# A change to a kernel

A Trainium2 kernel in raw Bass. Each change is traced through the code before it is run; then its result is given, and at the end why.

## The inputs

From the reference program:

~~~python
kernel_name = 'mk_conv_attn_hybrid_d2_conv_nchw256_r4_57004c'
~~~

The reference program's inputs, by name, type and shape:

~~~text
x: float32 [8, 64, 56, 56]
L0_conv_weight: float32 [64, 576]
L1_attn_Wq: float32 [64, 64]
L1_attn_bq: float32 [64]
L1_attn_Wk: float32 [64, 64]
L1_attn_bk: float32 [64]
L1_attn_Wv: float32 [64, 64]
L1_attn_bv: float32 [64]
L1_ffn_gate_w: float32 [64, 16]
L1_ffn_gate_b: float32 [16]
L1_ffn_w1: float32 [16, 64, 128]
L1_ffn_w2: float32 [16, 64, 128]
L1_ffn_w3: float32 [16, 128, 64]
~~~

## The kernel

This version passes the check below. Parts that the changes do not touch are left out, as marked.

~~~python
import concourse.bass as bass
from concourse import mybir
from contextlib import ExitStack
f32 = mybir.dt.float32
f32r = mybir.dt.float32r
i32 = mybir.dt.int32
u32 = mybir.dt.uint32
ALU = mybir.AluOpType
ACT = mybir.ActivationFunctionType
AX = mybir.AxisListType
BATCHES, CHANNELS, SIDE = 8, 64, 56
TOKENS = SIDE * SIDE
ROWS = 8
CHUNK = ROWS * SIDE
CHUNKS = TOKENS // CHUNK
ALL = BATCHES * CHUNKS
TILE = 112
PER = CHUNK // TILE
TILES = TOKENS // TILE
PAD = SIDE + 2
TAPS = 9
EXPERTS, HIDDEN, TOP = 16, 128, 2
SLOTS = 128
SORTED_MOST = TOP * TOKENS // SLOTS + EXPERTS - 1
SLICE = -(-SORTED_MOST // CHUNKS)
PAIRS = SLICE // 2
# ... lines 27 to 30 left out
FX_PARTS = ((0, 3), (3, PAIRS))
OCOLS = CHANNELS + 1
GN_EPS, LN_EPS = 1e-5, 1e-5
ONE = 1
# ... lines 35 to 46 stand in the diff
EXPERT_STEPS_ALONE = sorted(
    (at + 4 * g, order, name, g) for g in range(PAIRS) for at, order, name in
# ... lines 49 to 55 stand in the diff
class Link:
    def __init__(self, engine, sem, start):
        self.engine, self.sem, self.start, self.count = engine, sem, start, 0
    def __call__(self, instruction, apart=False):
# ... lines 60 to 62 left out
class At:
    def __init__(self, u, c):
        self.u, self.c, self.static = u, c, isinstance(c, int)
        self.n = CHUNKS * u + c
        self.attends = 0 <= u < BATCHES
        self.ahead = self.attends and not (u == BATCHES - 1 and self.static and c == CHUNKS - 1)
        self.next_u = u + 1 if self.static and c == CHUNKS - 1 else u
        self.next_c = 0 if self.static and c == CHUNKS - 1 else c + 1
    def index(self, stage):
        first = CHUNKS * self.u - LAG[stage] + (self.c if self.static else 1)
        last = first if self.static else first + CHUNKS - 3
        if last < 0:
            return 0
        if first >= ALL:
            return ALL
        return CHUNKS * self.u - LAG[stage] + self.c
    def active(self, stage):
        if stage == "held":
            return self.attends
        if stage == "stats":
            return 0 <= self.u + 2 < BATCHES
        first = CHUNKS * self.u - LAG[stage] + (self.c if self.static else 1)
        return 0 <= first < ALL
    def batch(self, stage):
        return (CHUNKS * self.u - LAG[stage] + (self.c if self.static else 1)) // CHUNKS
    def pair_count(self):
        return LAST_PAIRS if self.static and self.chunk("experts") == CHUNKS - 1 else PAIRS
    def pairs_before(self):
        index = self.index("experts")
        if isinstance(index, int):
            return index // CHUNKS * ALL_PAIRS + index % CHUNKS * PAIRS
        return self.batch("experts") * ALL_PAIRS + self.chunk("experts") * PAIRS
    def chunk(self, stage):
        return self.index(stage) - CHUNKS * self.batch(stage)
# ... lines 97 to 105 left out
def build(nc, x, conv_w, wq, bq, wk, bk, wv, bv, gate_w, gate_b, w1, w2, w3, out):
# ... lines 107 to 114 left out
    with ctx:
        def sb(name, shape, dt=f32):
            return ctx.enter_context(nc.sbuf_tensor(name, shape, dt))
        def pb(name, shape, dt=f32):
            return ctx.enter_context(nc.psum_tensor(name, shape, dt))
        ident = sb("ident", [128, 128])
        pair_mean = sb("pair_mean", [128, 128])
        before = sb("before", [TILE, TILE])
# ... lines 123 to 127 left out
        tile_f = sb("tile_f", [TILE, SORTED_TILES])
        not_first = sb("not_first", [TILE, EXPERTS * TILES])
        raw_w = sb("raw_w", [128, TAPS * CHANNELS])
        raw_a = sb("raw_a", [CHANNELS, 3, CHANNELS])
# ... lines 132 to 141 stand in the diff
        gate_s = sb("gate_s", [128, EXPERTS])
        gate_bb = sb("gate_bb", [TILE, EXPERTS])
        x_st = sb("x_st", [128, CHUNK])
        gn_stats = sb("gn_stats", [128, CHUNKS, 6])
        gn_mv = sb("gn_mv", [128, 2])
        gn_mean, gn_d, gn_q, gn_e, gn_var, gn_rstd, gn_bias = [
            sb(f"gn_{n}", [128, 1]) for n in ("mean", "d", "q", "e", "var", "rstd", "bias")]
# ... lines 149 to 152 left out
        x_conv = sb("x_conv", [128, CHUNK])
        tok = sb("tok", [TILE, TILES, CHANNELS])
        tok_held = sb("tok_held", [TILE, PER, CHANNELS])
        ln_s = sb("ln_s", [TILE, 4, PER])
        ln2_s = sb("ln2_s", [TILE, 4, PER])
        ln_c = sb("ln_c", [TILE, PER, CHANNELS])
        ln2_c = sb("ln2_c", [TILE, PER, CHANNELS])
# ... lines 160 to 172 stand in the diff
        xn2_now = sb("xn2_now", [TILE, PER, 128])
        xn2T = sb("xn2T", [128, CHUNK])
        logit = sb("logit", [TILE, PER, EXPERTS])
# ... lines 176 to 180 left out
        gates = sb("gates", [TILE, 4, 2, TILES])
# ... lines 182 to 208 left out
        first_st = sb("first_st", [128, 2 * CHUNK])
        spare = (first_st[:], w3s[:].rearrange("p e c -> p (e c)"),
                 fx[:].rearrange("p t a c -> p (t a c)"))
        first_image = [at[:, half * CHUNK:(half + 1) * CHUNK] for at in spare for half in range(2)] + [x_st[:]]
# ... lines 213 to 216 left out
        out_s = sb("out_s", [CHANNELS, CHUNK])
        ps_s = [pb(f"ps_s{i}", [128, 512]) for i in range(2)]
        ps_m = [pb(f"ps_m{i}", [128, 512]) for i in range(2)]
        ps_o = pb("ps_o", [128, 512])
        ps_x = pb("ps_x", [128, 512])
        ps_y = pb("ps_y", [128, 512])
        ps_z = pb("ps_z", [128, 512])
        started = ctx.enter_context(nc.semaphore("started"))
        names = """weights_in w12_in w_twice wt_done wt_ready w_link aug_link aug_ready qk_prod_done qk_hi_ready qk_ready consts pool_chain
# ... lines 226 to 229 left out
            qa_ready max_done max_red maxneg_ready shiftT_done shift_ready s_done p_ready pv_done
            z_ready outp_done o_link o_used t_out_dma
            ln2_link r_var r_rstd r_xn_ready r_t_done r_t_ready logit_done r_link gates_link logit_used gate_d_ready gate_e_ready
            gate_ready picks_ready total_done total_ready rank_done rank_ready rt_link slots_ready experts_ready
            slot_to_ready row_ready held scattered fx_a_in fx_b_in fx_t_done fx_hi_ready fx_lo_ready h_done th_ready f_link hid_ready ht_done
# ... lines 235 to 238 left out
        def cols(c):
            return bass.ds(c * CHUNK, CHUNK)
# ... lines 241 to 249 left out
        def _(sp):
            sp.wait_ge(started, 1)
            for half in range(2):
                for c in range(CHUNKS):
                    sp.dma_start(first_image[c][64 * half:64 * half + 64, :], x_v[0, :, c * CHUNK:(c + 1) * CHUNK])\
                        .then_inc(s["image_in"], 16)
            for half in range(2):
# ... lines 257 to 263 stand in the diff
            sp.dma_start(gate_s[0:CHANNELS, :], gate_w).then_inc(s["weights_in"], 16)
            def load_halo(b, c, first, rows, count):
                wait_apart(sp, s["xconv_ready"], ONE + count)
                for half in range(2):
                    sp.dma_start(xh[64 * half:64 * half + 64, rows, :].rearrange("p h w -> p (h w)"),
                                 x_v[b, :, bass.ds(first * SIDE, (rows.stop - rows.start) * SIDE)])\
                        .then_inc(s["xh_in"], 16)
            def load_slice(at, part):
                nxt = At(at.next_u, at.next_c) if at.static else None
                active, b, c, count = (at.active("experts"), at.batch("experts"), at.chunk("experts") + 1, PAIRS) \
                    if nxt is None else \
                    (nxt.active("experts"), nxt.batch("experts"), nxt.chunk("experts"), nxt.pair_count())
                first, last = FX_PARTS[part]
                if active and first < count:
                    if part == 0:
                        wait_apart(sp, s["scattered"], ZEROS + (b + 1) * (16 * TOP * TILES))
                    if at.active("experts"):
                        wait_apart(sp, s["fx_t_done"], ONE + at.pairs_before() + min(last, at.pair_count()))
                    last = min(last, count)
                    for twice in range(2):
                        sp.dma_start(fx[:, 2 * first:2 * last, twice, :],
                                     sorted_x[b % 2][bass.ds((c * SLICE + 2 * first) * SLOTS, 2 * (last - first) * SLOTS)]
                                     .rearrange("(t p) c -> p t c", p=SLOTS)).then_inc((s["fx_a_in"], s["fx_b_in"])[part], 16)
            def store_out(at):
                k = at.index("combine")
                wait_apart(sp, s["out_ready"], ONE + k + 1)
                sp.dma_start(out_v[at.batch("combine"), :, cols(at.chunk("combine"))], out_s[:]).then_inc(s["stored"], 16)
            def body(at, following=None):
                if at.active("stats") and at.u > -2:
                    n = at.n + 2 * CHUNKS
                    wait_apart(sp, s["stats_done"], ONE + n)
                    for half in range(2):
                        sp.dma_start(x_st[64 * half:64 * half + 64, :], x_v[at.u + 2, :, cols(at.c)])\
                            .then_inc(s["x_st_in"], 16)
                if at.active("combine"):
                    k = at.index("combine")
# ... lines 300 to 318 left out
                if at.active("pre") and following is not None:
                    b, c, rows = following
# ... lines 321 to 327 left out
                if at.active("experts"):
                    many = 2 * at.pair_count()
                    wait_apart(sp, s["fy_ready"], ONE + at.pairs_before() + at.pair_count())
                    if at.batch("experts") >= 2:
                        wait_apart(sp, s["gathered"], ZEROS + (at.batch("experts") - 1) * (16 * TOP * TILES))
# ... lines 333 to 348 left out
        def _(pool):
# ... lines 350 to 355 left out
            chain = Link(pool, s["pool_chain"], 0)
            chain(g.memset(ident[:], 0.0))
            chain(g.affine_select(out=ident[:], in_=ident[:], compare_op=ALU.not_equal, fill=1.0, base=0,
                                  pattern=[[-1, 128]], channel_multiplier=1))
            chain(g.memset(pair_mean[:], 0.5))
            pm = pair_mean[:].rearrange("p (j k) -> p j k", k=2)
            chain(g.affine_select(out=pm, in_=pm, compare_op=ALU.is_ge, fill=0.0, base=0,
                                  pattern=[[-2, 64], [0, 2]], channel_multiplier=1))
            chain(g.affine_select(out=pm, in_=pm, compare_op=ALU.is_ge, fill=0.0, base=1,
                                  pattern=[[2, 64], [0, 2]], channel_multiplier=-1))
            chain(g.memset(ones[:], 1.0))
            chain(g.affine_select(out=before[:], in_=ones[:], compare_op=ALU.is_gt, fill=0.0, base=0,
                                  pattern=[[1, TILE]], channel_multiplier=-1))
            chain(g.memset(minus_half[:], -0.5))
            for first, last in FX_PARTS:
                for j in range(2 * (last - first)):
                    chain(g.memset(digit[:, 2 * first + j:2 * first + j + 1], float(EXPERTS ** j)))
            chain(g.iota(expert_i[:], pattern=[[1, EXPERTS]], base=0, channel_multiplier=0))
            chain(g.iota(tile_i[:], pattern=[[SLOTS, SORTED_TILES]], base=0, channel_multiplier=0))
            chain(g.tensor_copy(expert_f[:], expert_i[:]))
            chain(g.tensor_copy(tile_f[:], tile_i[:]))
            chain(g.memset(not_first[:], 1.0))
            chain(g.memset(not_first[:].rearrange("p (e t) -> p e t", t=TILES)[:, :, 0:1], 0.0))
            for part in (xg_hi, xg_lo):
# ... lines 380 to 391 stand in the diff
            chain(g.memset(fy[:], 0.0))
            g.memset(gn_q[:], 0.0).then_inc(s["consts"], 1)
            for p in range(2):
# ... lines 395 to 400 left out
            def scatter(at):
                m, b = at.index("scatter"), at.batch("scatter")
# ... lines 403 to 407 left out
                g.tensor_copy(slot_to[:], slot[:, b % 4, :, tiles(at.chunk("scatter"))]).then_inc(s["slot_to_ready"], 1)
# ... lines 409 to 415 left out
            def gather(at):
                k, b = at.index("combine"), at.batch("combine")
                wait_apart(pool, s["fy_out"], ONE + (b + 1) * CHUNKS * 16)
                wait_apart(pool, s["c_ready"], ONE + k)
                g.tensor_copy(slot_of[:], slot[:, b % 4, :, tiles(at.chunk("combine"))]).then_inc(s["slot_of_ready"], 1)
# ... lines 421 to 426 left out
            def norm1(at):
                wait_apart(pool, s["ln_var"], ONE + at.index("pre") + 1)
                g.tensor_tensor(ln_s[:, 3, :], ln_s[:, 2, :], minus_half[0:TILE, :], ALU.pow).then_inc(s["ln_rstd"], 1)
            def norm2(at):
                wait_apart(pool, s["r_var"], ONE + at.index("post") + 1)
# ... lines 432 to 441 left out
        def _(act):
            a = nc.scalar
            act.wait_ge(started, 1)
            def normed(at):
                n, rows = at.index("pre"), halo(at)
                act.wait_ge(s["gn_scale_ready"], ONE + at.batch("pre") + 1)
# ... lines 448 to 451 left out
            def hold(at):
                wait_apart(act, s["o_used"], ONE + at.n)
                a.activation(tok_held[:], tok[:, tiles(at.c), :], ACT.Copy).then_inc(s["held"], 1)
            def tokens(at):
                n = at.index("pre")
                if at.attends:
                    act.wait_ge(s["held"], ONE + at.n + 1)
# ... lines 459 to 462 left out
            def turned(at):
                n = at.index("pre")
                act.wait_ge(s["xt_done"], ONE + n + 1)
                a.activation(k_a[at.batch("pre") % 2][:, cols(at.c)], ps_y[:, 0:CHUNK], ACT.Copy).then_inc(s["k_ready"], 1)
            def turned2(at):
# ... lines 468 to 470 left out
                a.activation(xn2T[:], ps_y[:, 0:CHUNK], ACT.Copy).then_inc(s["r_t_ready"], 1)
            def gate_exp(at):
# ... lines 473 to 475 left out
                a.activation(gate_e[:], gate_d[:], ACT.Exp).then_inc(s["gate_e_ready"], 1)
            def combined(at):
                k = at.index("combine")
                act.wait_ge(s["c_t_done"], ONE + k + 1)
                act.wait_ge(s["stored"], ONE + k * 16)
                a.activation(out_s[:], ps_y[0:CHANNELS, 0:CHUNK], ACT.Copy).then_inc(s["out_ready"], 1)
            def expert(at, name, pair):
                f = at.pairs_before() + pair
                if name == "fx":
                    act.wait_ge(s["fx_t_done"], ONE + f + 1)
                    act.wait_ge(s["h_done"], ONE + f)
                    a.activation(fx_hi[:], ps_z[:, 0:2 * SLOTS], ACT.Copy).then_inc(s["fx_hi_ready"], 1)
                elif name == "hidden":
                    act.wait_ge(s["h_done"], ONE + f + 1)
                    act.wait_ge(s["hid_ready"], ONE + f)
                    a.activation(th[:], ps_x[:].rearrange("p (t m h) -> p t m h", t=2, m=2)[:, :, 0, :],
                                 ACT.Tanh, scale=0.5).then_inc(s["th_ready"], 1)
                elif name == "turn":
                    act.wait_ge(s["ht_done"], ONE + f + 1)
                    act.wait_ge(s["y_done"], ONE + f)
                    a.activation(hidT[:], (ps_z if at.attends else ps_m[0])[:, 0:2 * SLOTS], ACT.Copy).then_inc(s["ht_ready"], 1)
                elif name == "down":
# ... lines 498 to 500 left out
                    a.activation(fy[:, 2 * pair:2 * pair + 2, :],
                                 (ps_x if at.attends else ps_m[1])[:, 0:2 * CHANNELS].rearrange("p (t c) -> p t c", c=CHANNELS),
                                 ACT.Copy, scale=0.5).then_inc(s["fy_ready"], 1)
            events = {"normed": normed, "hold": hold, "tokens": tokens, "turned": turned,
                      "turned2": turned2, "gate_exp": gate_exp, "combined": combined}
            def next_queries(n):
                act.wait_ge(s["q_done"], ONE + n + 1)
                a.activation(q_a[:, bass.ds(n % 2, 1), :].rearrange("p a c -> p (a c)"), ps_y[:, 0:CHUNK], ACT.Copy)\
                    .then_inc(s["qa_ready"], 1)
            def next_shift(n):
                wait_apart(act, s["shiftT_done"], ONE + n + 1)
                a.activation(q_a[0:1, bass.ds(n % 2, 1), :].rearrange("p a c -> p (a c)"), ps_y[0:1, 0:CHUNK], ACT.Copy)\
                    .then_inc(s["shift_ready"], 1)
            def body(at):
# ... lines 515 to 525 stand in the diff
                    for step, _, name, pair in (EXPERT_STEPS if at.attends else EXPERT_STEPS_ALONE):
                        if step == i and at.active("experts") and pair < at.pair_count():
# ... lines 528 to 534 stand in the diff
                    next_shift(0)
            iterations(act, body)
        @block.vector
# ... lines 538 to 544 stand in the diff
            hi = k_a[0][:, 0:512]
            minus = lambda m, many: raw_a[:, m, 0:1].to_broadcast([CHANNELS, many])
# ... lines 547 to 554 stand in the diff
                                         taps[:, m, :].unsqueeze(1).to_broadcast([128, 2, CHANNELS]))
                last.then_inc(s["w_twice"], 1)
                dve.wait_ge(s["wt_done"], ONE + g + 1)
                many = min(4, TAPS - 4 * g)
                to = wT[:, 4 * g:4 * g + many, :].rearrange("p a b -> p (a b)")
                v.tensor_copy(to[0:64, :], ps_x[0:64, 0:128 * many])
                v.tensor_copy(hi[64:128, 0:128 * many], ps_x[64:128, 0:128 * many]).then_inc(s["w_link"], 1)
                dve.wait_ge(s["w_link"], ONE + g + 1)
                v.tensor_tensor(to[64:128, :], ps_x[64:128, 0:128 * many], hi[64:128, 0:128 * many].bitcast(f32),
# ... lines 564 to 570 stand in the diff
                                   op0=ALU.mult, op1=ALU.subtract).then_inc(s["qk_ready"], 1)
            def expert_weights(pair):
                dve.wait_ge(s["w12_in"], ONE + (pair + 1) * 4 * 16)
                for m, raw in enumerate((th, up)):
                    to = w12[:, bass.ds(pair * 2, 2), m * HIDDEN:(m + 1) * HIDDEN]
                    hi = w_hi[:].rearrange("p (e h) -> p e h", h=HIDDEN)
                    v.tensor_copy(to[0:64], raw[0:64])
                    v.tensor_copy(hi[64:128], raw[64:128]).then_inc(s["w12_link"], 1)
                    dve.wait_ge(s["w12_link"], ONE + pair * 3 + 2 * m + 1)
                    last = v.tensor_tensor(to[64:128], raw[64:128], hi[64:128].bitcast(f32), ALU.subtract)
# ... lines 581 to 585 left out
            def layer_norm(link, source, var_sem, ln_c, ln_s):
                link(v.tensor_reduce(ln_s[:, 0, :], source, AX.X, ALU.add))
                link(v.tensor_scalar(ln_s[:, 1, :], ln_s[:, 0, :], 1.0 / CHANNELS, None, ALU.mult))
                link(v.tensor_tensor(ln_c[:], source, ln_s[:, 1, :].unsqueeze(2).to_broadcast([TILE, PER, CHANNELS]),
                                     ALU.subtract))
# ... lines 591 to 594 left out
            def stats(at):
# ... lines 596 to 610 left out
            def deviation(b):
# ... lines 612 to 617 left out
            def scale(b):
                link = Link(dve, s["gn_link"], b * 4 + 3)
                dve.wait_ge(s["gn_var_done"], ONE + b + 1)
                v.tensor_scalar(gn_var[:], ps_y[:, 1:2], GN_EPS, None, ALU.add).then_inc(s["gn_var_ready"], 1)
# ... lines 622 to 624 left out
            def normed(at):
                n, rows = at.index("pre"), halo(at)
# ... lines 627 to 629 left out
                v.tensor_copy(xg_hi[inner], xg_f[:, rows, :]).then_inc(s["xg_hi_ready"], 1)
# ... lines 631 to 638 left out
            def conv(at):
# ... lines 640 to 645 left out
            def norm1(at):
# ... lines 647 to 649 left out
            def apply1(at):
# ... lines 651 to 666 left out
            def reduces(n, which):
                for m in which:
                    dve.wait_ge(s["max_done"], ONE + n * TILES + (m + 1))
                    v.tensor_reduce(max_part[:, m % PER, m // PER:m // PER + 1],
                                    ps_m[m % 2][0:TILE, 0:CHUNK], AX.X, ALU.max).then_inc(s["max_red"], 1)
# ... lines 672 to 675 left out
            def attended(at):
# ... lines 677 to 679 left out
                dve.wait_ge(s["held"], ONE + r + 1)
# ... lines 681 to 683 left out
                for j in range(PER):
                    last = v.scalar_tensor_tensor(
# ... lines 686 to 689 left out
            def rows(at):
                m = at.index("scatter")
                dve.wait_ge(s["scattered"], ZEROS + m * (16 * TOP * PER))
                v.tensor_copy(row_now[:], xn2[:, tiles(at.chunk("scatter")), :]).then_inc(s["row_ready"], 1)
            def norm2(at):
# ... lines 695 to 697 left out
            def apply2(at):
                r = at.index("post")
                if at.active("scatter"):
                    dve.wait_ge(s["row_ready"], ONE + at.index("scatter") + 1)
                dve.wait_ge(s["r_rstd"], ONE + r + 1)
                for to in (xn2[:, tiles(at.chunk("post")), :], xn2_now[:, :, 0:CHANNELS]):
                    last = v.tensor_tensor(to, ln2_c[:], ln2_s[:, 3, :].unsqueeze(2).to_broadcast([TILE, PER, CHANNELS]),
                                           ALU.mult)
                last.then_inc(s["r_xn_ready"], 1)
            def gate(at):
                r, b, here = at.index("post"), at.batch("post"), tiles(at.chunk("post"))
# ... lines 709 to 719 left out
                v.tensor_tensor(gate_d[:], top8[:, :, 1], top8[:, :, 0], ALU.subtract).then_inc(s["gate_d_ready"], 1)
                link(last)
                link(v.tensor_copy(top_f[:], top8_i[:, :, 0:TOP]))
                for m, pick in enumerate((pick1, pick2)):
                    last = v.tensor_tensor(pick[:, :, here].rearrange("p e t -> p t e"),
# ... lines 725 to 728 left out
                r, b, here = at.index("post"), at.batch("post"), tiles(at.chunk("post"))
# ... lines 730 to 739 left out
            def route_total(b, link):
                dve.wait_ge(s["total_done"], ONE + b + 1)
                v.tensor_copy(flat3(in_tile), ps_y[0:TILE, 0:EXPERTS * TILES]).then_inc(s["total_ready"], 1)
                dve.wait_ge(s["total_ready"], ONE + b + 1)
            def route_rank(b, link):
# ... lines 745 to 748 left out
                v.tensor_tensor(flat3(upto), flat3(upto), ps_y[0:TILE, 0:EXPERTS * TILES], ALU.add).then_inc(s["rank_ready"], 1)
                dve.wait_ge(s["rank_ready"], ONE + b + 1)
            def route_runs(b, link):
                shift = SLOTS.bit_length() - 1
# ... lines 753 to 797 left out
            def combine(at):
                k, b = at.index("combine"), at.batch("combine")
# ... lines 800 to 802 left out
                for m, got in enumerate((got1, got2)):
                    last = v.tensor_tensor(got[:], got[:], gates[:, b % 4, m, tiles(at.chunk("combine"))].unsqueeze(2)
# ... lines 805 to 809 left out
            events = {"normed": normed, "convolved": conv, "norm1": norm1,
                      "apply1": apply1, "residual": attended, "rows": rows, "norm2": norm2, "apply2": apply2, "picked": gate,
                      "gates": gates_of, "combine": combine,
                      "stats": stats, "deviation": last_of_image(deviation), "scale": last_of_image(scale)}
            def body(at):
                routes = at.static and at.c == 0 and at.active("post")
                b = at.batch("post")
                done = 0
                link = Link(dve, s["rt_link"], b * 25)
                for i in range(TILES):
                    if at.ahead:
# ... lines 821 to 823 left out
                    for step, stage, name in STEPS:
                        if step == i and name in events and at.active(stage):
                            events[name](at)
                    for step, _, name, pair in (EXPERT_STEPS if at.attends else EXPERT_STEPS_ALONE):
                        if step == i and at.active("experts") and pair < at.pair_count():
# ... lines 829 to 831 left out
                    if routes and i == 14:
                        route_pick(b)
                    if routes and i in ROUTE:
# ... lines 835 to 841 stand in the diff
                    next_queries(0)
                    reduces(0, range(TILES))
                    max_total(0)
# ... lines 845 to 847 left out
        def _(pe):
            t = nc.tensor
            pe.wait_ge(started, 1)
            pe.wait_ge(s["consts"], ONE + 1)
            twice = xg_f[:].rearrange("p h w -> p (h w)")
# ... lines 853 to 859 stand in the diff
                    pe.wait_ge(s["w_twice"], ONE + m // 4 + 1)
                    pe.wait_ge(s["wt_ready"], ONE + m // 4)
                last = t.transpose(ps_x[:, 128 * (m % 4):128 * (m % 4) + 128], twice[:, m % 4 * 128:m % 4 * 128 + 128], ident[:])
# ... lines 863 to 866 left out
            def maxima(n, u, which):
                for m in which:
# ... lines 869 to 877 left out
                    t.matmul(ps_m[m % 2][0:TILE, 0:CHUNK],
                             q_a[:, bass.ds(n % 2, 1), j * TILE:(j + 1) * TILE].rearrange("p a c -> p (a c)"),
                             k_a[u % 2][:, kb * CHUNK:(kb + 1) * CHUNK], start=True, stop=True).then_inc(s["max_done"], 1)
            def shift(n):
                pe.wait_ge(s["maxneg_ready"], ONE + n + 1)
                for j in range(PER):
                    last = t.transpose(ps_y[:, j * TILE:(j + 1) * TILE],
                                       max_neg[:, j:j + 1].to_broadcast([TILE, 128]), ident[0:TILE, 0:TILE])
                last.then_inc(s["shiftT_done"], 1)
            def scores(at, i):
                p = at.u % 2
# ... lines 889 to 907 stand in the diff
                def take(self, *readers):
                    for name, count in self.readers:
                        wait_apart(pe, s[name], ONE + count)
                    self.readers = list(readers)
            bank_x, bank_y, bank_z, bank_turn, bank_down = Bank(), Bank(), Bank(), Bank(), Bank()
            def conv(at):
                n = at.index("pre")
                bank_z.take(("xconv_ready", n + 1))
                pe.wait_ge(s["xg_lo_ready"], ONE + n + 1)
                for k in range(TAPS):
                    for part in (xg_hi, xg_lo):
                        last = t.matmul(ps_z[:, 0:CHUNK], wT[:, k, :], part[:, k // 3:k // 3 + ROWS, k % 3:k % 3 + SIDE],
                                        start=(k == 0 and part is xg_hi), stop=(k == TAPS - 1 and part is xg_lo))
                last.then_inc(s["conv_done"], 1)
            def tokens(at):
                n = at.index("pre")
                bank_y.take(("tok_ready", n + 1))
                wait_apart(pe, s["xconv_ready"], ONE + n + 1)
                for j in range(PER):
                    last = t.transpose(ps_y[0:TILE, j * 128:(j + 1) * 128], x_conv[:, j * TILE:(j + 1) * TILE], ident[:])
                last.then_inc(s["tt_done"], 1)
            def turned(at):
                n = at.index("pre")
                bank_y.take(("k_ready", n + 1))
                pe.wait_ge(s["xn_ready"], ONE + n + 1)
                for j in range(PER):
                    last = t.transpose(ps_y[:, j * TILE:(j + 1) * TILE],
                                       xn[:, j, :, :].bitcast(f32).rearrange("p a b -> p (a b)"),
                                       ident[0:TILE, 0:TILE])
                last.then_inc(s["xt_done"], 1)
            def queries(n, u, c):
                bank_y.take(("q_ready", n + 1))
                pe.wait_ge(s["k_ready"], ONE + n + 1)
                t.matmul(ps_y[:, 0:CHUNK], qk_hi[:], k_a[u % 2][:, cols(c)], start=True, stop=False)
                t.matmul(ps_y[:, 0:CHUNK], qk_lo[:], k_a[u % 2][:, cols(c)], start=False, stop=True).then_inc(s["q_done"], 1)
            def attended(at):
                r = at.index("post")
                bank_y.take(("o_used", r + 1))
                pe.wait_ge(s["z_ready"], ONE + r + 1)
                for j in range(PER):
                    last = t.matmul(ps_y[0:TILE, j * OCOLS:(j + 1) * OCOLS], z_s[:, j * TILE:(j + 1) * TILE], w_out[:],
                                    start=True, stop=True)
                last.then_inc(s["outp_done"], 1)
            def turned2(at):
# ... lines 952 to 957 left out
            def gate(at):
# ... lines 959 to 964 left out
            def combined(at):
# ... lines 966 to 971 left out
            def mean(at):
                if at.static and at.c == CHUNKS - 1:
# ... lines 974 to 976 left out
                    t.matmul(ps_y[:, 0:1], pair_mean[:], gn_mv[:, 0:1], start=True, stop=True).then_inc(s["gn_mean_done"], 1)
            def variance(at):
                if at.static and at.c == CHUNKS - 1:
                    b = at.u + 2
                    pe.wait_ge(s["gn_dev_ready"], ONE + b + 1)
                    t.matmul(ps_y[:, 1:2], pair_mean[:], gn_e[:], start=True, stop=True).then_inc(s["gn_var_done"], 1)
            flat_picks = picks[:].rearrange("p e t -> p (e t)")
            def route_total(b):
                bank_y.take(("total_ready", b + 1))
                pe.wait_ge(s["picks_ready"], ONE + b + 1)
                t.matmul(ps_y[0:TILE, 0:EXPERTS * TILES], ones[:], flat_picks, start=True, stop=True).then_inc(s["total_done"], 1)
            def route_rank(b):
                bank_y.take(("rank_ready", b + 1))
                t.matmul(ps_y[0:TILE, 0:EXPERTS * TILES], before[:], flat_picks, start=True, stop=True).then_inc(s["rank_done"], 1)
            picked = {}
            def expert(at, name, pair):
                f = at.pairs_before() + pair
                if name == "fx":
                    if pair == FX_PARTS[0][0]:
                        pe.wait_ge(s["fx_a_in"], ONE + (at.index("experts") + 1) * 32)
                    if pair == FX_PARTS[1][0]:
                        pe.wait_ge(s["fx_b_in"], ONE + (at.batch("experts") * (CHUNKS - 1) + at.chunk("experts") + 1) * 32)
                    if pair == 0:
                        pe.wait_ge(s["w3_in"], ONE + 16)
                        pe.wait_ge(s["experts_ready"], ONE + at.batch("experts") + 1)
# ... lines 1002 to 1013 left out
                elif name == "hidden":
                    bank_x.take(("hid_ready", f + 1))
                    pe.wait_ge(s["fx_lo_ready"], ONE + f + 1)
                    for j in range(2):
                        for part in (fx_hi, fx_lo):
                            last = t.matmul(ps_x[:, j * 2 * HIDDEN:(j + 1) * 2 * HIDDEN], part[:, j * SLOTS:(j + 1) * SLOTS],
                                            w12[:, bass.ds(picked[2 * pair + j], 1), :].rearrange("p a b -> p (a b)"),
                                            start=(part is fx_hi), stop=(part is fx_lo))
                    last.then_inc(s["h_done"], 1)
                elif name == "turn":
                    (bank_z if at.attends else bank_turn).take(("ht_ready", f + 1))
                    pe.wait_ge(s["hid_ready"], ONE + f + 1)
                    for j in range(2):
                        last = t.transpose((ps_z if at.attends else ps_m[0])[:, j * SLOTS:(j + 1) * SLOTS], hid[:, j, :],
                                           ident[:])
                    last.then_inc(s["ht_done"], 1)
                elif name == "down":
                    (bank_x if at.attends else bank_down).take(("fy_ready", f + 1))
                    pe.wait_ge(s["ht_ready"], ONE + f + 1)
                    for j in range(2):
                        last = t.matmul((ps_x if at.attends else ps_m[1])[:, j * CHANNELS:(j + 1) * CHANNELS], hidT[:, j * SLOTS:(j + 1) * SLOTS],
                                        w3s[:, bass.ds(picked[2 * pair + j], 1), :].rearrange("p a b -> p (a b)"),
                                        start=True, stop=True)
                    last.then_inc(s["y_done"], 1)
            events = {"conv": conv, "tokens": tokens, "turned": turned,
                      "attended": attended, "turned2": turned2, "gate": gate, "combined": combined, "mean": mean,
                      "variance": variance}
            def body(at):
                pre, post, k = (at.index(n) for n in ("pre", "post", "combine"))
                bank_x.readers = [("fy_ready", at.pairs_before())]
                bank_z.readers = [("ht_ready", at.pairs_before()), ("xconv_ready", pre)]
                bank_turn.readers = [("ht_ready", at.pairs_before()), ("max_red", ALL * TILES)]
                bank_down.readers = [("fy_ready", at.pairs_before()), ("max_red", ALL * TILES)]
                bank_y.readers = [] if at.attends and not (at.static and at.c == 0) else \
                    [("k_ready", pre), ("logit_used", post), ("out_ready", k),
                     ("rank_ready", min(max(at.u - (at.static and at.c == 0), 0), BATCHES)),
                     ("gn_var_ready", min(max(at.u + 2, 0), BATCHES))]
                routes = at.static and at.c == 0 and at.active("post")
                done = 0
                for i in range(TILES):
                    if at.attends:
                        scores(at, i)
# ... lines 1056 to 1063 stand in the diff
                    if i == NEXT_QUERIES and at.ahead:
                        queries(at.n + 1, at.next_u, at.next_c)
                    for step, stage, name in STEPS:
                        if step == i and name in events and at.active(stage):
                            events[name](at)
# ... lines 1069 to 1085 stand in the diff
                    bank_y.take()
                    shift(0)
            iterations(pe, body)
def max_reach(i):
    return min(TILES, max(0, -(-(i - MAX_FROM + 1) * TILES // (MAX_TO - MAX_FROM))))
# ... lines 1091 to 1105 left out
~~~

## The check

Each version is built for the chip and then run in the instruction-level simulator with its race detector on. The run must end, and the outputs must be finite and agree with the reference within bounds. A version can fail by a data race, a semaphore race, a deadlock, NaN or inf, wrong values, a read of memory that it has not written, or a refusal by the build. The simulator fills memory that was never written with NaN and refuses most reads of bytes that still belong to an earlier tile. The race detector takes semaphore waits and drains, with what follows from them, as order. Queue order serves between TensorE's matmuls and transposes, except in the row-tile case below; on another engine it does not order a compute instruction's write after an earlier compute instruction's read, whatever the distance. It also counts as data races, when nothing orders them, two engines on one PSUM bank and 32-partition quadrant, reads included; two matmuls from different row tiles of one tiling mode into one bank and quadrant; and two Pool instructions in which different Q7 cores both read or both write the same 16 partitions, the cores being counted from each operand's start partition. A wait on an engine's compute instruction covers its earlier compute instructions. Most reads of SBUF or PSUM bytes last written under another tensor's name are refused, padding included.

## Change 1, to the kernel above

~~~diff
--- before.py
+++ after.py
@@ -35,12 +35,12 @@
 ZEROS = 16 * CHUNKS
 assert SLICE % 2 == 0 and TOKENS % CHUNK == 0 and 0 < LAST_PAIRS <= FX_PARTS[0][1]
 LAG = {"pre": -CHUNKS, "post": 1, "scatter": 1 + CHUNKS, "experts": 1 + 2 * CHUNKS, "combine": 1 + 3 * CHUNKS}
-STEPS = [(2, "post", "attended"), (2, "pre", "normed"), (3, "post", "residual"), (3, "post", "norm2"),
-         (3, "scatter", "rows"), (4, "held", "hold"), (4, "pre", "conv"), (4, "pre", "convolved"), (5, "post", "apply2"),
-         (6, "post", "turned2"), (7, "pre", "tokens"), (8, "pre", "norm1"),
-         (9, "post", "gate"), (10, "post", "picked"), (11, "post", "gate_exp"), (11, "pre", "apply1"),
-         (12, "post", "gates"), (13, "pre", "turned"), (19, "combine", "combine"), (21, "combine", "combined"), (23, "stats", "stats"),
-         (24, "stats", "mean"), (25, "stats", "deviation"), (26, "stats", "variance"), (27, "stats", "scale")]
+STEPS = [(2, "pre", "normed"), (3, "scatter", "rows"),
+         (4, "post", "attended"), (4, "post", "residual"), (4, "post", "norm2"), (4, "pre", "conv"), (4, "pre", "convolved"),
+         (6, "held", "hold"), (6, "post", "apply2"), (7, "pre", "tokens"), (8, "post", "turned2"), (8, "pre", "norm1"),
+         (10, "post", "gate"), (11, "post", "picked"), (12, "post", "gate_exp"), (12, "pre", "apply1"),
+         (13, "post", "gates"), (14, "pre", "turned"), (19, "combine", "combine"), (21, "combine", "combined"), (21, "stats", "stats"),
+         (22, "stats", "mean"), (23, "stats", "deviation"), (24, "stats", "variance"), (25, "stats", "scale")]
 EXPERT_STEPS = sorted(
     (at + 5 * g, order, name, g) for g in range(PAIRS) for at, order, name in
     ((1, 1, "fx"), (1, 2, "fx_low"), (3, 3, "hidden"), (3, 4, "gated"), (5, 0, "turn"), (7, 2, "down")))
@@ -49,7 +49,11 @@
     ((0, 0, "fx"), (0, 1, "fx_low"), (3, 0, "hidden"), (3, 1, "gated"), (5, 0, "turn"), (8, 1, "down")))
 NEXT_QUERIES = 0
 KEYS = slice(1, CHANNELS)
-MAX_FROM, MAX_TO = 2, 27
+MAX_FROM, MAX_TO = 2, 25
+GROUP = 4
+Z_AFTER = 2
+PROBS = 8
+SHIFT = 26
 def wait_apart(engine, sem, value):
     engine.wait_ge(sem, value)
     engine.nop(nofuse=True)
@@ -132,10 +136,10 @@
         wT = sb("wT", [128, TAPS, 128], f32r)
         wq_a = sb("wq_a", [CHANNELS, 2, CHANNELS])
         wk_a = sb("wk_a", [CHANNELS, 2, CHANNELS])
-        wv_a = sb("wv_a", [CHANNELS, CHANNELS])
+        wv_a = sb("wv_a", [CHANNELS, 2, CHANNELS])
         qk_hi = sb("qk_hi", [128, 128], f32r)
         qk_lo = sb("qk_lo", [128, 128], f32r)
-        w_out = sb("w_out", [OCOLS, OCOLS])
+        w_out = sb("w_out", [128, OCOLS])
         w_hi = sb("w_hi", [128, 2 * HIDDEN], f32r)
         w12 = sb("w12", [128, EXPERTS, 2 * HIDDEN], f32r)
         w3s = sb("w3s", [HIDDEN, EXPERTS, CHANNELS])
@@ -160,13 +164,13 @@
         ln_q = sb("ln_q", [TILE, PER, CHANNELS])
         xn = sb("xn", [TILE, PER, 2, CHANNELS], f32r)
         k_a = [sb(f"k_a{p}", [128, TOKENS], f32r) for p in range(2)]
-        v_s = [sb(f"v_s{p}", [TILE, TILES, OCOLS]) for p in range(2)]
+        v_s = [sb(f"v_s{p}", [TILE, TILES, CHANNELS]) for p in range(2)]
         q_a = sb("q_a", [128, 2, CHUNK], f32r)
         q_b = sb("q_b", [128, 2, CHUNK], f32r)
-        prob = [sb(f"prob{i}", [TILE, CHUNK]) for i in range(4)]
+        prob = [sb(f"prob{i}", [TILE, CHUNK]) for i in range(PROBS)]
         max_part = sb("max_part", [TILE, PER, CHUNKS])
         max_neg = sb("max_neg", [TILE, PER])
-        z_s = sb("z_s", [OCOLS, CHUNK])
+        z_s = sb("z_s", [128, CHUNK])
         row_inv = sb("row_inv", [TILE, PER])
         t_now = sb("t_now", [TILE, PER, CHANNELS])
         xn2 = sb("xn2", [TILE, TILES, CHANNELS])
@@ -257,7 +261,7 @@
                 sp.dma_start(raw_w[64 * half:64 * half + 64, :], conv_w).then_inc(s["weights_in"], 16)
             for m, w in enumerate((wq, wk, wv)):
                 sp.dma_start(raw_a[:, m, :], w).then_inc(s["weights_in"], 16)
-            for to, bias in ((wq_a[:, 0, 0:1], bq), (wk_a[:, 1, 0:1], bk), (wv_a[:, 0:1], bv)):
+            for to, bias in ((wq_a[:, 0, 0:1], bq), (wk_a[:, 1, 0:1], bk), (wv_a[:, 0, 0:1], bv), (wv_a[:, 1, 0:1], bv)):
                 sp.dma_start(to, bias.rearrange("(c a) -> c a", a=1)).then_inc(s["weights_in"], 16)
             sp.dma_start(gate_bb[:], gate_b.rearrange("(a c) -> a c", a=1).partition_broadcast(TILE)
                          .rearrange("p a c -> p (a c)")).then_inc(s["weights_in"], 16)
@@ -380,12 +384,12 @@
                 chain(g.memset(part[:].bitcast(f32), 0.0))
             for p in range(2):
                 chain(g.memset(v_s[p][:, :, 0:1], 1.0))
-                chain(g.memset(v_s[p][:, :, CHANNELS:OCOLS], 0.0))
             chain(g.memset(xn[:, :, :, 0:1].bitcast(f32), 1.0))
             chain(g.memset(wq_a[:, 1, 0:1], 0.0))
             chain(g.memset(wk_a[:, 0, 0:1], 0.0))
             chain(g.memset(w_out[:], 0.0))
-            chain(g.memset(w_out[0:1, CHANNELS:OCOLS], 1.0))
+            for half in range(2):
+                chain(g.memset(w_out[64 * half:64 * half + 1, CHANNELS:OCOLS], 1.0))
             chain(g.memset(gate_s[CHANNELS:128, :], 0.0))
             chain(g.memset(xn2_now[:, :, CHANNELS:128], 0.0))
             chain(g.memset(t_out[:, :, CHANNELS:128], 0.0))
@@ -515,11 +519,11 @@
                 for i in range(TILES):
                     if at.attends:
                         act.wait_ge(s["s_done"], ONE + at.n * TILES + (i + 1))
-                        a.activation(prob[i % 4][:], ps_s[i % 2][0:TILE, 0:CHUNK], ACT.Exp).then_inc(s["p_ready"], 1)
-                    if i == 0 and at.active("post"):
+                        a.activation(prob[(at.n * TILES + i) % PROBS][:], ps_s[i % 2][0:TILE, 0:CHUNK], ACT.Exp).then_inc(s["p_ready"], 1)
+                    if i == Z_AFTER and at.active("post"):
                         act.wait_ge(s["pv_done"], ONE + at.index("post") * TILES + TILES)
                         act.wait_ge(s["outp_done"], ONE + at.index("post"))
-                        a.activation(z_s[:], ps_o[0:OCOLS, 0:CHUNK], ACT.Copy).then_inc(s["z_ready"], 1)
+                        a.activation(z_s[:], ps_o[:, 0:CHUNK], ACT.Copy).then_inc(s["z_ready"], 1)
                     for step, stage, name in STEPS:
                         if step == i and name in events and at.active(stage):
                             events[name](at)
@@ -528,7 +532,7 @@
                             expert(at, name, pair)
                     if i == NEXT_QUERIES and at.ahead:
                         next_queries(at.n + 1)
-                    if i == TILES - 1 and at.ahead:
+                    if i == SHIFT and at.ahead:
                         next_shift(at.n + 1)
                 if at.u == -1 and at.static and at.c == CHUNKS - 1:
                     next_queries(0)
@@ -538,7 +542,7 @@
         def _(dve):
             v = nc.vector
             dve.wait_ge(started, 1)
-            dve.wait_ge(s["weights_in"], ONE + 16 * 10)
+            dve.wait_ge(s["weights_in"], ONE + 16 * 11)
             dve.wait_ge(s["consts"], ONE + 1)
             taps = raw_w[:, 0:TAPS * CHANNELS].rearrange("p (c k) -> p k c", k=TAPS)
             twice = xg_f[:].rearrange("p h w -> p (h w)")[:, 0:512]
@@ -547,8 +551,8 @@
             for twin in range(2):
                 v.tensor_tensor(wq_a[:, twin, KEYS], raw_a[:, 0, KEYS], minus(0, CHANNELS - 1), ALU.subtract)
                 v.tensor_tensor(wk_a[:, twin, KEYS], raw_a[:, 1, KEYS], minus(1, CHANNELS - 1), ALU.subtract)
-            v.tensor_tensor(wv_a[:, KEYS], raw_a[:, 2, KEYS], minus(2, CHANNELS - 1), ALU.subtract)\
-                .then_inc(s["aug_ready"], 1)
+                last = v.tensor_tensor(wv_a[:, twin, KEYS], raw_a[:, 2, KEYS], minus(2, CHANNELS - 1), ALU.subtract)
+            last.then_inc(s["aug_ready"], 1)
             for g in range(3):
                 for m in range(4 * g, min(4 * g + 4, TAPS)):
                     last = v.tensor_copy(twice[:, m % 4 * 128:m % 4 * 128 + 128].rearrange("p (a b) -> p a b", a=2),
@@ -564,7 +568,7 @@
                                 ALU.subtract).then_inc(s["wt_ready"], 1)
                 dve.wait_ge(s["wt_ready"], ONE + g + 1)
             dve.wait_ge(s["qk_prod_done"], ONE + 1)
-            v.tensor_copy(w_out[0:CHANNELS, 0:CHANNELS], ps_y[0:CHANNELS, 128:128 + CHANNELS])
+            v.tensor_copy(w_out[:, 0:CHANNELS], ps_y[:, 128:128 + CHANNELS])
             v.tensor_scalar(qk_hi[:], ps_y[:, 0:128], 0.125, None, ALU.mult).then_inc(s["qk_hi_ready"], 1)
             dve.wait_ge(s["qk_hi_ready"], ONE + 1)
             v.scalar_tensor_tensor(out=qk_lo[:], in0=ps_y[:, 0:128], scalar=0.125, in1=qk_hi[:].bitcast(f32),
@@ -835,7 +839,7 @@
                         ROUTE[i](b, link)
                     if i == NEXT_QUERIES and at.ahead:
                         next_queries(at.n + 1)
-                    if i == TILES - 1 and at.ahead:
+                    if i == MAX_TO and at.ahead:
                         max_total(at.n + 1)
                 assert not routes or link.count == 25, link.count
                 if at.u == -1 and at.static and at.c == CHUNKS - 1:
@@ -853,7 +857,7 @@
             pe.wait_ge(s["aug_ready"], ONE + 1)
             t.matmul(ps_y[:, 0:128], wq_a[:].rearrange("p a c -> p (a c)"), wk_a[:].rearrange("p a c -> p (a c)"),
                      start=True, stop=True)
-            t.transpose(ps_y[0:CHANNELS, 128:128 + CHANNELS], wv_a[:], ident[0:CHANNELS, 0:CHANNELS])\
+            t.transpose(ps_y[:, 128:128 + CHANNELS], wv_a[:].rearrange("p a c -> p (a c)"), ident[0:CHANNELS, 0:CHANNELS])\
                 .then_inc(s["qk_prod_done"], 1)
             for m in range(TAPS):
                 if m % 4 == 0:
@@ -889,19 +893,21 @@
                 if i == 0:
                     pe.wait_ge(s["shift_ready"], ONE + at.n + 1)
                     pe.wait_ge(s["q_ready"], ONE + at.n + 1)
-                if i >= 2:
+                if at.n * TILES + i >= 2:
                     pe.wait_ge(s["p_ready"], ONE + at.n * TILES + (i - 1))
                 keys, now = slice(i * TILE, (i + 1) * TILE), bass.ds(at.n % 2, 1)
                 t.matmul(ps_s[i % 2][0:TILE, 0:CHUNK], k_a[p][:, keys], q_a[:, now, :].rearrange("p a c -> p (a c)"),
                          start=True, stop=False)
                 t.matmul(ps_s[i % 2][0:TILE, 0:CHUNK], k_a[p][:, keys], q_b[:, now, :].rearrange("p a c -> p (a c)"),
                          start=False, stop=True).then_inc(s["s_done"], 1)
-            def weigh(at, i):
-                if i == 0:
-                    pe.wait_ge(s["z_ready"], ONE + at.n)
-                pe.wait_ge(s["p_ready"], ONE + at.n * TILES + (i + 1))
-                t.matmul(ps_o[0:OCOLS, 0:CHUNK], v_s[at.u % 2][:, i, :], prob[i % 4][:], start=(i == 0),
-                         stop=(i == TILES - 1)).then_inc(s["pv_done"], 1)
+            def weigh(n, u, first):
+                if first == 0:
+                    pe.wait_ge(s["z_ready"], ONE + n)
+                for i in range(first, first + GROUP):
+                    pe.wait_ge(s["p_ready"], ONE + n * TILES + (i + 1))
+                    side = 64 * (i % 2)
+                    t.matmul(ps_o[side:side + CHANNELS, 0:CHUNK], v_s[u % 2][:, i, :], prob[(n * TILES + i) % PROBS][:],
+                             start=(i < 2), stop=(i >= TILES - 2)).then_inc(s["pv_done"], 1)
             class Bank:
                 def __init__(self):
                     self.readers = []
@@ -1056,8 +1062,11 @@
                     reach = max_reach(i)
                     if at.ahead:
                         maxima(at.n + 1, at.next_u, range(done, min(done + 1, reach)))
-                    if at.attends and i >= 2:
-                        weigh(at, i - 2)
+                    first = i - 1 - GROUP
+                    if i % GROUP == 1 and first >= 0 and at.attends:
+                        weigh(at.n, at.u, first)
+                    if i == 1 and at.active("post"):
+                        weigh(at.index("post"), at.batch("post"), TILES - GROUP)
                     if at.ahead:
                         maxima(at.n + 1, at.next_u, range(min(done + 1, reach), reach))
                         done = reach
@@ -1069,17 +1078,13 @@
                     for step, _, name, pair in (EXPERT_STEPS if at.attends else EXPERT_STEPS_ALONE):
                         if step == i and at.active("experts") and pair < at.pair_count():
                             expert(at, name, pair)
+                    if i == SHIFT and at.ahead:
+                        bank_y.take()
+                        shift(at.n + 1)
                     if routes and i == 15:
                         route_total(at.batch("post"))
                     if routes and i == 16:
                         route_rank(at.batch("post"))
-                if at.attends:
-                    weigh(at, TILES - 2)
-                if at.ahead:
-                    bank_y.take()
-                    shift(at.n + 1)
-                if at.attends:
-                    weigh(at, TILES - 1)
                 if at.u == -1 and at.static and at.c == CHUNKS - 1:
                     queries(0, 0, 0)
                     maxima(0, 0, range(TILES))
~~~

### Trace

1. Hunks in order.
 - `STEPS` is reordered: post work goes later (attended 2 to 4, turned2 6 to 8), stats earlier (23-27 to 21-25).
 - `MAX_TO` becomes 25. `GROUP = 4`, `Z_AFTER = 2`, `PROBS = 8`, `SHIFT = 26` are new.
 - `wv_a` is twinned, `w_out` and `z_s` get 128 partitions, `v_s` loses a column, `prob` has 8 buffers.
 - The SP loads one more bias; the DVE's `weights_in` count goes from 10 to 11.
 - The Pool memsets ones in rows 0 and 64 of `w_out`.
 - ACT indexes `prob` by `(at.n * TILES + i) % PROBS`, copies `z_s` at i=2 and shifts at i=26.
 - DVE writes both halves of `wv_a`, fills 128 rows of `w_out`, and runs `max_total` at 25.
 - PE transposes 128 columns, waits by `at.n * TILES + i >= 2`, weighs in groups of four into two halves of `ps_o`, and shifts at 26.

2. `weights_in`. The printed loads are raw_w 2, raw_a 3, biases 4, gate_bb 1, gate_s 1, which is 11. The DVE's `16 * 11` equals the new total.

3. The weights. `wv_a` viewed as [64, 128] is transposed to `ps_y[:, 128:192]`, fp32 into PSUM, and the DVE copies all 128 rows to `w_out[:, 0:64]`. Column 0 of each twin comes by DMA, columns 1-63 from the DVE; `last` increments after both twins. Column 64 of `w_out` is 1 in rows 0 and 64, where each half of z holds its sum of probabilities, because `v_s` column 0 is 1. Adding both halves in the K=128 product gives the same numerator and denominator as before. The Pool writes start at partitions 0 and 64. This part is arithmetically sound.

4. `ps_o`. Even tiles write partitions 0-63, odd tiles 64-127, each with K=112 and M=64. These are column tiles of one row span; the Trainium skill's PSUM page lets different column tiles use one bank on disjoint partitions. `start=(i < 2)` clears quadrants 0-1 at i=0 and 2-3 at i=1, so neither clears the other's bits. `z_s` reads all 128 partitions, all written.

5. Can the eight `prob` buffers be overwritten while still read? With integer n, tile g uses slot g % 8. Groups run at i=5 (tiles 0-3), 9, 13, 17, 21, 25 (tiles 20-23), and at i=1 of the next trip (24-27). The exp of tile 8 waits for `s_done` of scores(8), issued after the weigh at i=5. The middle exp of tile 20 follows weigh 12-15 at i=17. Next trip, i=0 reuses tile 20's slot after i=25, and i=4 reuses tile 24's slot after i=1. The `s_done` wait covers the earlier PE reads, so the order holds.

6. Can it deadlock? PE at i=1 needs the prior trip's `p_ready` up to 28; ACT produced these with no dependence on that weigh. ACT's z copy at i=2 waits for `pv_done`, emitted at PE i=1; exp 2 needs scores(2), which needs only exp 0. PE i=5 waits `z_ready` n, set at i=2. PE attended at 4 waits `z_ready` r+1, already issued by ACT's program order. After the last image, at u=8, c=0, the weigh at i=1 is guarded only by `at.active("post")`, so the final group still runs. These dependencies are acyclic.

7. The shift. `max_reach(24)` is ceil(23*28/23) = 28, so maxima finish by i=24; DVE `max_total` is at 25, PE shift at 26, ACT `next_shift` at 26. Variance is at 24 and scale at 25, and `bank_y.take()` waits for pending readers. Nothing printed writes `ps_y` between the shift and the next scores(0), which waits for `shift_ready`. At c=0 the readers are re-armed with completed counts. Parts of the mean and gate code are left out.

8. The other moved steps. Hold at 6 comes before tokens at 7 on ACT; residual at 4 needs `held` r+1 from the previous trip. Rows at 3 precedes apply2 at 6. Gates at 13 precede `route_pick` at 14, and turned at 14 precedes route_total at 15. No inversion is visible.

9. What is `at.n` at a middle trip? `self.static = isinstance(c, int)`, and the non-static branch uses `last = first + CHUNKS - 3`: one body stands for five chunks, c = 1 to 5. Such a c is not a Python integer. Consistent with that, buffers that vary with n are one tensor sliced by `bass.ds(n % 2, 1)`, while Python lists such as `k_a[at.batch("pre") % 2]` use `batch`, which replaces a non-static c by 1 and stays an integer. The generator of the trips is left out.

10. Does the new index survive it? `prob` is a list: `prob = [sb(f"prob{i}", ...) for i in range(PROBS)]`. The old `prob[i % 4]` used only i. The new `prob[(at.n * TILES + i) % PROBS]` carries c: 28 mod 8 is 4, so the slot is (4n + i) mod 8. For i=0 it is slot 4 at odd n and slot 0 at even n. One body for c=1 to 5 needs both, and no constant serves. A register-valued expression cannot choose among eight separately allocated Python tensors. `weigh` has the same indexing. The condition `if at.n * TILES + i >= 2` is likewise a Python `if` over that value.

11. Could the expression fold to a constant? At u=0, n equals c, so the parity stays unknown; 7u adds only a constant. It does not fold. Only a body expanded with integer c would escape, and the static test speaks against that.

12. Space: `prob` grows by four buffers of 1792 bytes, 7168 bytes per partition; the total cannot be formed from the printed lines.

13. Weighing: the ring, banks and waits hold for integer n. The list index by a loop-dependent n is met while the code is being generated, before any simulation. The forecast is a refusal at build, with the unseen trip generator as the remaining doubt.

Verdict before the run: the build refuses it (chance of passing: 30 in 100).

### Result

The version passed the check. It also gave the right result on a Trainium2 chip.

## Why change 1 passed

A near version failed with a data race:

~~~text
PsumBankConflict: PSUM bank conflict (core 0): PE WRITE(ps_s1) and the earlier Activation READ(ps_s1) both use PSUM bank 1, partitions 0-31, and nothing orders them: the earlier instruction is Activation instruction #57 and engine PE is only synchronized with Activation instructions through #56.
Prior Instruction I-6288 : ACT Activation wait:S[s_done]>=29 out=[dt.float32@prob3_set:[[448, 112], [1, 448]]] in=[dt.float32@ps_s1_set:[[512, 112], [1, 448]], 0, 1, 0] func=ActivationFunctionType.Exp  update:S[p_ready]++1
[cut]
~~~

From that version to this one:

~~~diff
--- before.py
+++ after.py
@@ -894,5 +894,5 @@
                     pe.wait_ge(s["shift_ready"], ONE + at.n + 1)
                     pe.wait_ge(s["q_ready"], ONE + at.n + 1)
-                if i >= 2:
+                if at.n * TILES + i >= 2:
                     pe.wait_ge(s["p_ready"], ONE + at.n * TILES + (i - 1))
                 keys, now = slice(i * TILE, (i + 1) * TILE), bass.ds(at.n % 2, 1)
~~~

The easiest place to break is the two score banks across a trip boundary. `scores` opens each trip by writing `ps_s[i % 2]`, which the previous trip's last exps read. Before, the trip end ran `weigh(at, TILES - 1)`, which waited on `p_ready` for exp 27. The change moves that last group to i=1, after `scores(at, 1)`, and moves `next_shift` to `SHIFT`, before exp 27 on ACT. So `shift_ready` covers ACT only through exp 26.

`if at.n * TILES + i >= 2:` closes the gap. At n=1, i=1 it waits for `p_ready` >= 1 + 28 + 0 = 29, the value after exp 27 of n=0. At i=0 the wait is 28, exp 26.

With `if i >= 2:` both waits vanish. The message names that pair: a PE write of `ps_s1` against I-6288, which waits for `s_done` >= 29 and writes `prob3`: n=0, i=27, slot 27 % 8. PE was synchronized only through instruction #56, one short of #57.

The rule is in the PSUM skill page and the message: two engines on one bank and quadrant need an order. On the chip such a collision is an error; no chip run of the near version is shown. Why the `prob` index builds in every trip no printed line settles.

The trace in hindsight. Steps 9 to 11, and the forecast that step 13 draws from them, went wrong: "A register-valued expression cannot choose among eight separately allocated Python tensors" was carried to a refusal. That holds only if a non-integer `c` reaches the index. The `isinstance(c, int)` test and the non-static branch show that the code provides for such a `c`, not that this build uses one there. "The static test speaks against that" was an inference, and the build accepted both `prob[(at.n * TILES + i) % PROBS]` and the Python `if`.

The place no step visited is `ps_s`. Step 5 followed only the `prob` slots, and step 10 treated `if at.n * TILES + i >= 2` as a type question. The printed removal of `weigh(at, TILES - 1)` from the trip end, and `SHIFT = 26` against exp 27, show that its wait had to be replaced; 1 + 28 + 0 = 29 shows that it was. The slot, weight and bank arithmetic of steps 2 to 5 recounts correctly.

To carry over. When a software-pipelining change moves a consumer past a trip boundary, list the waits its old position supplied to later writes of other buffers, and check by count that the first trips' new waits reach the last read of each PSUM bank.
